# A change to a kernel

A Trainium2 kernel in raw Bass. Each change is traced through the code before it is run; then its result is given, and at the end why.

## The inputs

The reference program's inputs, by name, type and shape:

~~~text
L0_attn_a_x: float32 [2, 1024, 128]
L0_attn_a_Wq: float32 [128, 128]
L0_attn_a_bq: float32 [128]
L0_attn_a_Wk: float32 [128, 128]
L0_attn_a_bk: float32 [128]
L0_attn_a_Wv: float32 [128, 128]
L0_attn_a_bv: float32 [128]
L0_attn_a_Wo: float32 [128, 128]
L0_attn_a_bo: float32 [128]
L0_attn_b_Wq: float32 [128, 128]
L0_attn_b_bq: float32 [128]
L0_attn_b_Wk: float32 [128, 128]
L0_attn_b_bk: float32 [128]
L0_attn_b_Wv: float32 [128, 128]
L0_attn_b_bv: float32 [128]
L0_attn_b_Wo: float32 [128, 128]
L0_attn_b_bo: float32 [128]
L0_ffn_gate_w: float32 [64, 128]
L0_ffn_gate_bias: float32 [64]
L0_ffn_eg_w: float32 [64, 64, 128]
L0_ffn_eu_w: float32 [64, 64, 128]
L0_ffn_ed_w: float32 [64, 128, 64]
L0_ffn_sg_w: float32 [128, 128]
L0_ffn_su_w: float32 [128, 128]
L0_ffn_sd_w: float32 [128, 128]
~~~

## The kernel

This version passes the check below. Parts that the changes do not touch are left out, as marked.

~~~python
from contextlib import ExitStack
import concourse.bass as bass
from concourse import mybir
F32 = mybir.dt.float32
BF16 = mybir.dt.bfloat16
F16 = mybir.dt.float16
I32 = mybir.dt.int32
U32 = mybir.dt.uint32
ACT = mybir.ActivationFunctionType
ALU = mybir.AluOpType
AX = mybir.AxisListType
P = 128
B, S, C = 2, 1024, 128
NT = B * S // P
TB = S // P
# ... lines 16 to 21 left out
SLOTS = 6
# ... lines 23 to 25 left out
HALF = P // 2
# ... lines 27 to 39 left out
def semaphore(nc, env, name):
    env.semaphores.append(nc.alloc_semaphore(name))
    return env.semaphores[-1]
def end_of_layer(nc, env, keep=0):
    nc.clear_and_free_semaphores(env.semaphores[keep:])
    nc.all_engine_barrier()
    env.semaphores = env.semaphores[:keep]
def load_group(sp, env, n, k):
    for slot, slots, *part in RUNS:
        for t, w in ((env.qs[k], 0), (env.ks[k], 1)):
            for half in range(2):
                rows = HALF * half + slot * HD
                sp.dma_start(t[rows:rows + slots * HD, :, :].rearrange("p j t -> p (j t)"),
                             env.stackn[w, n, part[w] * HD:(part[w] + slots) * HD,
                                        half * PAIR * S:(half + 1) * PAIR * S]).then_inc(env.loaded[k], 16)
def attend_full(nc, env, tag):
# ... lines 56 to 61 left out
    with ExitStack() as ctx:
        sb = lambda n, s, d: ctx.enter_context(nc.sbuf_tensor(f"{tag}_{n}", s, d))
        ps = lambda n, s, d: ctx.enter_context(nc.psum_tensor(f"{tag}_{n}", s, d))
        sem = lambda n: semaphore(nc, env, f"{tag}_{n}")
# ... lines 66 to 77 left out
        (v_ready, sc_done, red_done, m_step, turned, m_copied, max_ready,
         st_done, exp_done, pv_done, u_out, excess_ready, minus_ready, mx_set) = map(sem, (
# ... lines 80 to 84 left out
        raw = [flat(w[:, 0:TB, :]) for w in weights.raw]
        tiles = lambda a: a.rearrange("p (t c) -> p t c", t=TB)
# ... lines 87 to 91 left out
        send = env.sends[0]
# ... lines 93 to 144 left out
        def _(sp):
# ... lines 146 to 156 left out
            sp.wait_ge(env.stored[1], STORES)
# ... lines 158 to 167 left out
            for i in range(CUT_RING):
                sp.wait_ge(weights.stored[i], 16 * sum(stores_of(q) for q in range(i, len(PIECES), CUT_RING)))
        @block.gpsimd
        def _(pool):
# ... lines 172 to 193 left out
            rest_of(qkv_gpsimd(pool, env, v2, 1))
# ... lines 195 to 209 left out
                if nxt:
                    cut_max(n + 1)
            stages(stage)
# ... lines 213 to 218 stand in the diff
                i = 4 * blk + part
                kind, half, h = entries(n, blk)[part]
                jp, qt = blk // TB, blk % TB
                rows = slice(HALF * half, HALF * half + MAXROW)
# ... lines 223 to 232 left out
            def transposed(n, k, s, jp):
                qh, kc = s // TB, s % TB
                pe.wait_ge(exp_done, n * 2 * STEPS + 2 * s + jp + 1)
                for half in (1, 0):
                    rows = slice(HALF * half, HALF * half + KROWS)
                    mm = pe.matmul(st[jp][:, half, :], ks[k][rows, jp, kc * P:(kc + 1) * P],
# ... lines 239 to 310 left out
        def _(act):
            act.sem_inc(exp_done, FREE)
            def zero_rows(part):
                b, i = part // (ZERO_PARTS // B), part % (ZERO_PARTS // B)
                many = B * BLOCKS // ZERO_PARTS
# ... lines 316 to 337 left out
            def sums_out(n, half):
                act.wait_ge(pv_done, ONE + n * STEPS + TB * (half + 1))
# ... lines 340 to 383 left out
        def _(dve):
# ... lines 385 to 387 left out
            def reduce_block(n, k, blk):
                for part in range(4):
                    kind, half, h = entries(n, blk)[part]
# ... lines 391 to 425 left out
            dve.wait_ge(weights.low, len(PIECES))
# ... lines 427 to 435 left out
def attend_banded(nc, env, tag):
# ... lines 437 to 443 left out
    with ExitStack() as ctx:
        sb = lambda n, s, d: ctx.enter_context(nc.sbuf_tensor(f"{tag}_{n}", s, d))
        ps = lambda n, s, d: ctx.enter_context(nc.psum_tensor(f"{tag}_{n}", s, d))
        sem = lambda n: semaphore(nc, env, f"{tag}_{n}")
# ... lines 448 to 458 left out
        (v_ready, sc_done, red_done, m_step, turned, m_copied, max_ready,
         st_done, exp_done, pv_done, u_out) = map(sem, (
# ... lines 461 to 465 left out
        send = env.sends[0]
# ... lines 467 to 478 left out
        def _(sp):
# ... lines 480 to 487 left out
            def stage(r, k, nxt, nxt2):
                n = r * 3 + k
                if nxt2:
                    sp.wait_ge(st_done, ONE + n * 2 * STEPS)
                    sp.sem_inc(env.sp_passed, 1)
                    if n + 2 == G:
                        sp.wait_ge(env.stored[1], STORES)
# ... lines 495 to 499 left out
        def _(pool):
# ... lines 501 to 518 left out
            def stage(r, k, nxt, nxt2):
# ... lines 520 to 526 left out
                if n == 0:
                    rest_of(norm_of_batch_gpsimd(pool, env, n2))
                if nxt:
                    cut_max(n + 1, (k + 1) % 3)
                if n == G + 1:
                    rest_of(norm_of_batch_gpsimd(pool, env, n1))
# ... lines 533 to 538 stand in the diff
                first = 0 if qt else WIN
                rows = slice(HALF * pr, HALF * pr + MAXROW)
                pe.wait_ge(red_done, n * 2 * STEPS + 2 * qt + pr + 1)
                for h in range(2):
# ... lines 543 to 573 left out
            second, first = second_batch(), first_batch()
# ... lines 575 to 622 left out
        def _(act):
# ... lines 624 to 630 left out
            def second_batch():
                yield from norm_of_batch_scalar(act, env, n2, bank)
                yield from qkv_scalar(act, env, v2, bank, 1)
                for i in range(2):
                    act.wait_ge(v2.low_ready, 2 * i + 2)
                    act.wait_ge(v2.mid_ready, 2 * i + 2)
                    for g in range(G):
                        act.dma_start(env.stack[i, G + g].rearrange("s r t -> r s t"),
                                      v2.part[32 * g:32 * g + 32, i, :, :]).then_inc(env.stored[1], 16)
# ... lines 640 to 644 left out
            second, first = second_batch(), first_batch()
            copy_max(0)
            def stage(r, k, nxt, nxt2):
# ... lines 648 to 651 left out
                for s in range(STEPS):
# ... lines 653 to 661 left out
                    if s in (TB // 2, STEPS - 1):
                        half = 0 if s == TB // 2 else 1
                        act.wait_ge(pv_done, ONE + n * STEPS + TB // 2 * (half + 1))
                        act.copy(env.u[:, bass.ds(n, 1), half * CH:(half + 1) * CH].rearrange("p o c -> p (o c)"),
                                 pv[half][:, :]).then_inc(u_out, 1)
# ... lines 667 to 672 left out
        def _(dve):
# ... lines 674 to 683 left out
            second, first = second_batch(), first_batch()
# ... lines 685 to 717 left out
def start(nc, env, d):
    env.loaded = [semaphore(nc, env, f"A_loaded{i}") for i in range(3)]
    env.stored = [semaphore(nc, env, f"A_stored{b}") for b in range(B)]
    with ExitStack() as ctx:
        sem = lambda n: semaphore(nc, env, f"start_{n}")
        x_in, x1_in, projections_in, loaded, made, ones_set, keys_set, biased, first_stored = map(sem, (
# ... lines 724 to 726 left out
        second = env.second = norm_buffers(nc, ctx, env, "startln2", (
# ... lines 728 to 733 left out
        def load_half_group(eng, w):
            t = (env.qs, env.ks)[w][0]
            for slot, slots, *part in RUNS:
                for half in range(2):
                    rows = HALF * half + slot * HD
                    eng.dma_start(t[rows:rows + slots * HD, :, :].rearrange("p j t -> p (j t)"),
                                  env.stackn[w, 0, part[w] * HD:(part[w] + slots) * HD,
                                             half * PAIR * S:(half + 1) * PAIR * S]).then_inc(env.loaded[0], 16)
        @block.sync
        def _(sp):
# ... lines 744 to 761 left out
            sp.wait_ge(env.stored[0], STORES - 32)
# ... lines 763 to 863 left out
    env.wqk, env.bqk, env.wv, env.bv = a.wqk, a.bqk, a.wv, a.bv
def use_output(env, a):
    env.wo, env.bo = a.wo, a.bo
def banded_attention(nc, env, tag, held):
    env.stored = [semaphore(nc, env, f"{tag}_stored{b}") for b in range(B)]
    attend_banded(nc, env, tag + "att")
    end_of_layer(nc, env, held)
E, GROUPS, TOPG, TOPK = 64, 8, 4, 6
SHARED = 2
PAIRS = (E + SHARED) // 2
ROWS = SHARED + E
EXP_BITS = 0x7F800000
HALF_TOP = 2.0 ** 14
PIECE = 11
PIECES = [(i, j) for i in range(3) for j in range(0, PAIRS, PIECE)]
CUT_RING = 3
# ... lines 880 to 882 left out
def splitter(nc, ctx, env, d):
    sb = lambda n, s, t: ctx.enter_context(nc.sbuf_tensor(f"split_{n}", s, t))
    sem = lambda n: semaphore(nc, env, f"split_{n}")
    w = Env()
    w.raw = [sb(f"raw{q}", [P, PIECE, P], F32) for q in range(len(PIECES))]
    w.cut = [sb(f"cut{i}", [P, PIECE, 2, P], F16) for i in range(CUT_RING)]
# ... lines 889 to 892 left out
    w.raw_in = [sem(f"raw_in{q}") for q in range(len(PIECES))]
    w.stored = [sem(f"stored{i}") for i in range(CUT_RING)]
    w.topped, w.reduced, w.step, w.scaled, w.high, w.low = map(sem, ("topped", "reduced", "step", "scaled", "high", "low"))
    w.sources = [d[n].rearrange("p (j c) -> p j c", c=P) for n in ("wg", "wu", "wd")]
    return w
def split_load(sp, w, wave):
    for q in WAVES[wave]:
        i, j = PIECES[q]
        sp.dma_start(w.raw[q][:, :, :], w.sources[i][:, j:j + PIECE, :]).then_inc(w.raw_in[q], 16)
def split_tops(dve, w, part):
    for q in TOPS[part]:
        dve.wait_ge(w.raw_in[q], 16)
        dve.tensor_reduce(w.top[:, q:q + 1], w.raw[q][:, :, :].rearrange("p j c -> p (j c)"), AX.X, ALU.max,
                          apply_absolute_value=True).then_inc(w.topped, 1)
def pieces_of(n):
# ... lines 908 to 914 stand in the diff
        sp.wait_ge(w.low, q + 1)
        cut, stored = w.cut[q % CUT_RING], w.stored[q % CUT_RING]
        if i < 2:
            parts = cut[:, :, :, :].rearrange("p j a c -> p (j a c)").rearrange("p (a n) -> p a n", a=2)
            for a in range(2):
# ... lines 920 to 936 stand in the diff
    pool.wait_ge(w.reduced, 1)
    pool.wait_ge(w.step, 4)
def split_gpsimd(pool, w, n):
    for q in pieces_of(n):
# ... lines 941 to 951 stand in the diff
        pool.wait_ge(w.high, q + 1)
        pool.tensor_tensor(low, raw, high, ALU.subtract).then_inc(w.low, 1)
        pool.wait_ge(w.low, q + 1)
# ... lines 955 to 972 left out
def side_banks(nc, ctx, tag):
    return [ctx.enter_context(nc.psum_tensor(f"{tag}_side{i}", [P, CH], F32)) for i in range(3)]
def rest_of(parts):
    for _ in parts:
        pass
def out_buffers(nc, ctx, env, tag, xb=None):
# ... lines 979 to 981 left out
    o.att, o.attT = sb("att", [P, 2, C]), sb("attT", [P, 2, C])
    o.xb = xb or sb("xb", [P, TB, C])
    o.ut_done, o.rden_ready, o.att_ready, o.at_done, o.attT_ready, o.out_done, o.xb_ready, o.x_ready = (
        semaphore(nc, env, f"{tag}_{n}") for n in (
            "ut_done", "rden_ready", "att_ready", "at_done", "attT_ready", "out_done", "xb_ready", "x_ready"))
# ... lines 987 to 990 left out
def out_tensor(pe, env, o, bank, b):
    def turn(i):
        for h in range(2):
# ... lines 994 to 998 left out
            mm.then_inc(o.ut_done, 1)
# ... lines 1000 to 1031 left out
def out_vector(dve, env, o, bank, b, copies=False):
    def divide(i):
        heads = [bank[h][:, :].rearrange("p (h i) -> p h i", h=H) for h in range(2)]
        for h in range(2):
            dve.wait_ge(o.ut_done, 2 * i + h + 1)
# ... lines 1037 to 1069 left out
def out_by_tiles_tensor(pe, env, o, bank, b):
    def turn(t):
# ... lines 1072 to 1075 left out
        mm.then_inc(o.ut_done, 1)
# ... lines 1077 to 1104 left out
def out_by_tiles_vector(dve, env, o, bank, b):
    def divide(t):
        heads = bank[0][:, :].rearrange("p (h i) -> p h i", h=H)
        dve.wait_ge(o.ut_done, t + 1)
# ... lines 1109 to 1131 left out
def norm_buffers(nc, ctx, env, tag, tiles=None):
# ... lines 1133 to 1137 left out
    n.step, n.var_ready, n.root_ready, n.xn_ready, n.turned, n.copied = (semaphore(nc, env, f"{tag}_{x}") for x in (
        "step", "var_ready", "root_ready", "xn_ready", "turned", "copied"))
    return n
def norm_of_batch_vector(dve, env, n, b, bank=None):
# ... lines 1142 to 1182 left out
def norm_of_batch_scalar(act, env, n, bank, slots=NORM_SLOTS):
# ... lines 1184 to 1189 left out
def norm_of_batch_tensor(pe, env, n, bank, slots=NORM_SLOTS):
# ... lines 1191 to 1198 left out
def route_buffers(nc, ctx, env, tag, tiles=None):
# ... lines 1200 to 1204 left out
    q.lg_done, q.sig_ready, q.step, q.masked_ready, q.inv_ready, q.weighted_ready, q.kept = (
        semaphore(nc, env, f"{tag}_{n}") for n in (
# ... lines 1207 to 1216 left out
def route_tensor(pe, env, n, q, bank, slots=ROUTE_SLOTS):
# ... lines 1218 to 1225 left out
def route_scalar(act, env, n, q, bank, b, copies=True, slots=ROUTE_SLOTS):
# ... lines 1227 to 1238 left out
def route_gpsimd(pool, env, n, q, send, b):
# ... lines 1240 to 1244 left out
    for c in range(2):
        tiles = slice(4 * c, 4 * c + 4)
# ... lines 1247 to 1255 left out
def route_vector(dve, env, n, q, send, lows=None):
# ... lines 1257 to 1296 left out
    for c in range(send.tiles // 4):
        tiles = slice(4 * c, 4 * c + 4)
        dve.wait_ge(n.xn_ready, 4 * c + 4)
        dve.tensor_copy(send.row[:, tiles, 0:C], n.xn[:, tiles, :]).then_inc(send.high_ready, 1)
        yield
    if lows is not None:
        for c in range(send.tiles // 4):
            tiles = slice(4 * c, 4 * c + 4)
# ... lines 1305 to 1338 left out
def send_buffers(nc, ctx, tag, tiles, row=None):
    sb = lambda n, s, t=F32: ctx.enter_context(nc.sbuf_tensor(f"{tag}_{n}", s, t))
    send = Env()
    send.tiles = tiles
    send.row = sb("row", [P, TB, 2 * C], F16) if row is None else row
    send.place, send.weighted = sb("place", [P, TB, E]), sb("weighted", [P, TB, E])
    send.top, send.index, send.weight = sb("top", [P, TB, 8]), sb("index", [P, TB, 8], I32), sb("weight", [P, TB, 8])
    send.count, send.blocks, send.ends = sb("count", [P, E], I32), sb("blocks", [P, E]), sb("ends", [P, E])
    send.jump, send.below, send.under = sb("jump", [P, E]), sb("below", [P, 1]), send.blocks
    send.back, send.within = sb("back", [P, TB, 8], I32), send.count[:, :].rearrange("p (t k) -> p t k", t=TB)
    send.row_f, send.expert = sb("row_f", [1, P]), sb("expert", [1, P], I32)
    return send
def dispatch_semaphores(nc, env, tag, send):
    (send.high_ready, send.low_ready, send.counted, send.step, send.over_ready, send.ranked, send.below_ready,
     send.turned, send.place_ready, send.index_ready, send.expert_ready, send.back_ready) = (semaphore(nc, env, f"{tag}_{n}") for n in (
# ... lines 1354 to 1377 left out
def dispatch_vector(dve, env, q, send, bank):
# ... lines 1379 to 1414 left out
    done(dve.tensor_scalar(send.row_f[:, :], bank[1][0:1, E:E + P], float(E - 1), float(HALF), ALU.min, ALU.mult))
# ... lines 1416 to 1424 left out
    dve.tensor_tensor(back, back, within, ALU.bitwise_or).then_inc(send.back_ready, 1)
    dve.wait_ge(send.back_ready, 1)
    yield
# ... lines 1428 to 1443 stand in the diff
def qkv_buffers(nc, ctx, env, tag, tiles=None):
    sb = lambda n, s, t: ctx.enter_context(nc.sbuf_tensor(f"{tag}_{n}", s, t))
    v = Env()
    v.rest, v.part = tiles or (sb("rest", [P, 3, CH], F32), sb("part", [P, 2, 3, S], BF16))
    v.mm_done, v.high_ready, v.rest_ready, v.mid_ready, v.low_ready, v.v_done, v.v_out = (
        semaphore(nc, env, f"{tag}_{x}") for x in (
# ... lines 1450 to 1473 left out
def qkv_scalar(act, env, v, bank, b):
    def high(k):
# ... lines 1476 to 1490 left out
def store_stacks(sp, env, v, b, which=(0, 1), first_stored=None):
# ... lines 1492 to 1498 left out
def qkv_vector(dve, env, v, bank, b, lows=True):
# ... lines 1500 to 1506 left out
    def low(k):
# ... lines 1508 to 1524 left out
    low(0)
    rest(2)
    yield
    low(1)
    rest(3)
    yield
    low(2)
    yield
    low(3)
# ... lines 1534 to 1536 left out
def qkv_gpsimd(pool, env, v, b):
    for k, (i, c) in enumerate(QK):
        pool.wait_ge(v.rest_ready, k + 1)
        pool.wait_ge(v.mid_ready, k + 1)
        pool.tensor_tensor(v.part[:, i, LOW[i], c * CH:(c + 1) * CH], v.rest[:, k % 3, :],
                           v.part[:, i, MID[i], c * CH:(c + 1) * CH], ALU.subtract).then_inc(v.low_ready, 1)
# ... lines 1543 to 1549 stand in the diff
def gather_tile(pool, env, j, rows, done, slots=range(SLOTS)):
    for k in slots:
        pool.indirect_dma_start(rows[:, k, :], None, env.slots_out[j // TB], bass.IndirectOffsetOnAxis(
            ap=env.sends[j // TB].back[:, j % TB, k:k + 1].bitcast(U32), axis=0)).then_inc(done, 16)
def combine_tile(dve, env, j, rows, step, before, done):
    for k in range(SLOTS):
        if k:
            dve.wait_ge(step, before + k)
        dve.scalar_tensor_tensor(env.x[:, j, :], rows[:, k, :], env.sends[j // TB].weight[:, j % TB, k:k + 1],
                                 env.x[:, j, :], ALU.mult, ALU.add).then_inc(done if k == SLOTS - 1 else step, 1)
def experts(nc, env, tag, last):
    N = sum(QUADS)
    BOTH = sum(TILES_SENT)
    D = PAIRS_OF_EXPERTS
    LAG = 3
    place = lambda i: (0, i) if i < QUADS[0] else (1, i - QUADS[0])
    with ExitStack() as ctx:
        sb = lambda n, s, t: ctx.enter_context(nc.sbuf_tensor(f"{tag}_{n}", s, t))
        ps = lambda n, s, t: ctx.enter_context(nc.psum_tensor(f"{tag}_{n}", s, t))
        sem = lambda n: semaphore(nc, env, f"{tag}_{n}")
        spare = [env.queries[:, i, :, :].rearrange("p j t -> p (j t)") for i in range(3)]
        first, shared_w = sb("first", [P, 4, E * HALF], F16), sb("shared", [P, 6, P], F16)
        second = env.u[:, :, :].rearrange("p n t -> p (n t)").bitcast(F16)
        second_w = second.rearrange("p (q n) -> p q n", q=4)
        all_in = sb("rows_in", [P, X_RING, 2, CH], F16)
        rows_in = [all_in[:, i, :, :] for i in range(X_RING)]
        wide, narrow = sb("wide", [P, 2, CH], F32), sb("narrow", [P, 4, CH], F16)
        sil, hid = ([wide[:, w, i * CH // 2:(i + 1) * CH // 2].rearrange("p (j c) -> p j c", j=4) for i in range(2)] for w in range(2))
        parts = [narrow[:, i, :].rearrange("p (j a c) -> p j a c", j=4, a=2) for i in range(2)]
        turned = [narrow[:, 2 + i, :] for i in range(2)]
        rows_out = [env.vn[:, 2 * i:2 * i + 2, :, :].rearrange("p n t c -> p (n t c)") for i in range(OUT_RING)]
        rows_back = [sb(f"rows_back{i}", [P, SLOTS, C], F32) for i in range(BACK_RING)]
        under = sb("under", [P, E], F32)
        pair_w = sb("pairs", [P, CB_RING, 2, P], F16)
        comb = narrow[:, 0, :].bitcast(F32).rearrange("p (t e) -> p t e", t=TB // 2)
        all_cb, all_hid = sb("cb", [P, CB_RING, CH], F32), sb("d_hid", [P, 3, CH], F32)
        cb, d_hid = [all_cb[:, i, :] for i in range(CB_RING)], [all_hid[:, i, :] for i in range(3)]
        combT = all_cb[0:E, CB_RING - 1, :]
# ... lines 1588 to 1590 left out
        ident_h = sb("ident_h", [P, P], F16)
        shared_sil, shared_hid = spare[1].bitcast(F32)[:, 0:CH], spare[1].bitcast(F32)[:, CH:2 * CH]
        shared_high, shared_low = ([spare[2].bitcast(F16)[:, (2 * w + i) * CH:(2 * w + i + 1) * CH] for i in range(2)] for w in range(2))
# ... lines 1594 to 1599 left out
        flip = [bank[i][:, :].bitcast(F16)[:, 0:CH] for i in range(2)]
        (first_in, second_in, shared_in, gu_done, sil_ready, hid_ready, high_ready, low_ready, flipped, turned_ready,
         y_done) = map(sem, ("first_in", "second_in", "shared_in", "gu_done", "sil_ready", "hid_ready", "high_ready",
                                    "low_ready", "flipped", "turned_ready", "y_done"))
        y_out = [sem(f"y_out{i}") for i in range(2)]
        (s_gate, s_up, s_sil, s_hid, s_high, s_low, s_down, s_added, ident_ready, extracted, combine_step, combined,
         out_done) = map(sem, ("s_gate", "s_up", "s_sil", "s_hid", "s_high", "s_low", "s_down", "s_added", "ident_ready",
                               "extracted", "combine_step", "combined", "out_done"))
        (comb_ready, comb_turned, comb_copied, comb_stored, d_gate, d_up, d_sil_ready, d_up_ready, d_hid_ready,
         d_high_ready, d_low_of_vector, d_low_of_pool, d_down, sum_ready, back_done, added) = map(sem, (
            "comb_ready", "comb_turned", "comb_copied", "comb_stored", "d_gate", "d_up", "d_sil_ready",
            "d_up_ready", "d_hid_ready", "d_high_ready", "d_low_of_vector", "d_low_of_pool", "d_down", "sum_ready",
            "back_done", "added"))
        pairs_in = [sem(f"pairs_in{i}") for i in range(CB_RING)]
        cb_in = [sem(f"cb_in{i}") for i in range(CB_RING)]
# ... lines 1615 to 1621 stand in the diff
                     norm_buffers(nc, ctx, env, tag + "ln", (tiles(spare[1].bitcast(F32)), spare[2].bitcast(F32))),
                     route_buffers(nc, ctx, env, tag + "rt", (tiles(d_hid[0]), tiles(d_hid[1]), tiles(marks[:, 0:CH]),
                                                              tiles(marks[:, CH:2 * CH]), tiles(more[:, 0:CH]),
                                                              tiles(more[:, CH:2 * CH]))))
        sends = env.sends
        dispatch_semaphores(nc, env, tag + "ds", sends[1])
        if not last:
            n2, v2 = norm_buffers(nc, ctx, env, tag + "qln", (tiles(env.u[:, 0, :]), env.u[:, 1, :])), qkv_buffers(nc, ctx, env, tag + "qkv", (
# ... lines 1630 to 1633 left out
        def wait_for_low(engine, q):
            if q < TAKES_OVER:
                engine.wait_ge(d_low_of_vector, q + 1)
            else:
                engine.wait_ge(d_low_of_pool, q - TAKES_OVER + 1)
        @block.sync
        def _(sp):
            def load_quad(i):
                b, g = place(i)
                if g == 0:
                    sp.wait_ge(env.scattered[b], ALL_SENT[b])
# ... lines 1645 to 1647 left out
                                       env.slots_in[b][g * CH:(g + 1) * CH, :]).then_inc(rows_loaded[i % X_RING], 16)
            for i in range(2):
                for h in range(2):
                    sp.dma_start(shared_w[:, 2 * i + h, :],
# ... lines 1652 to 1668 stand in the diff
                    sp.dma_start(cb[p % CB_RING][HALF * e:HALF * e + HALF, :],
                                 env.comb_d[p, e:e + 1, :].to_broadcast([HALF, CH])).then_inc(cb_in[p % CB_RING], 16)
            if last:
                rows = env.out.rearrange("b s c -> (b s) c").rearrange("(t p) c -> p t c", p=P)
# ... lines 1673 to 1679 left out
            else:
                store_stacks(sp, env, v2, 0)
                sp.wait_ge(env.stored[0], STORES)
                load_group(sp, env, 0, 0)
        @block.tensor
        def _(pe):
            of_block = {}
            def weights_of(i):
                b, g = place(i)
                many = 4 * GROUPS_OF_QUADS[g]
                blocks = range(4 * i, 4 * i + many)
                f = g - FIXED
                handles = [pe.alloc_register(f"{tag}_expert{j}") for j in blocks]
                pe.load(handles, sends[b].expert[0:1, 4 * f:4 * f + many])
                for j, h in zip(blocks, handles):
                    of_block[j] = pe.snap(h, donate=True, min_val=0, max_val=(E - 1) * HALF)
            def weights(t, a, i, j):
                b, g = place(i)
                if g < FIXED:
                    return t[:, 2 * a:2 * a + 2, (4 * g + j) * HALF:(4 * g + j + 1) * HALF]
                return t[:, 2 * a:2 * a + 2, bass.ds(of_block[4 * i + j], HALF)]
            def gate_up(i):
                b, g = place(i)
                if i == QUADS[0]:
                    pe.wait_ge(sends[1].expert_ready, 1)
# ... lines 1705 to 1710 left out
                for j in range(4):
                    high, low = (weights(first, a, i, j) for a in range(2))
                    to = gu[i % 2][:, j * P:(j + 1) * P].rearrange("p (g c) -> p g c", g=2)
                    rows = slice(j * P, (j + 1) * P)
                    pe.matmul(to, x[:, 0, rows], high, start=True, stop=False)
                    pe.matmul(to, x[:, 0, rows], low, start=False, stop=False)
                    mm = pe.matmul(to, x[:, 1, rows], high, start=False, stop=True)
                mm.then_inc(gu_done, 1)
            def turn(i):
# ... lines 1720 to 1723 left out
                for j in range(4):
                    mm = pe.transpose(flip[i % 2][:, j * P:(j + 1) * P],
                                      parts[i % 2][:, j, :, :].rearrange("p a c -> p (a c)"), ident_h[:, :])
# ... lines 1727 to 1733 stand in the diff
                for j in range(4):
                    high, low = (weights(second_w, a, i, j) for a in range(2))
                    to, rows = y[i % 2][:, j * P:(j + 1) * P].rearrange("p (q c) -> p q c", q=2), turned[i % 2][:, j * P:(j + 1) * P]
                    pe.matmul(to, rows, high, start=True, stop=False)
                    mm = pe.matmul(to, rows, low, start=False, stop=True)
                mm.then_inc(y_done, 1)
            def shared(c):
# ... lines 1741 to 1748 left out
                for i, done in enumerate((s_gate, s_up)):
                    high, low = shared_w[:, 2 * i, :], shared_w[:, 2 * i + 1, :]
                    pe.matmul(gu[i][:, :], high, env.xh[:, cs], start=True, stop=False)
                    pe.matmul(gu[i][:, :], high, env.xl[:, cs], start=False, stop=False)
                    pe.matmul(gu[i][:, :], low, env.xh[:, cs], start=False, stop=True).then_inc(done, 1)
            def shared_back(c):
# ... lines 1755 to 1758 left out
                for t in range(4):
                    to, rows = y[c % 2][:, t * P:(t + 1) * P], slice(t * P, (t + 1) * P)
                    pe.matmul(to, shared_high[c % 2][:, rows], shared_w[:, 4, :], start=True, stop=False)
                    pe.matmul(to, shared_high[c % 2][:, rows], shared_w[:, 5, :], start=False, stop=False)
                    mm = pe.matmul(to, shared_low[c % 2][:, rows], shared_w[:, 4, :], start=False, stop=True)
                mm.then_inc(s_down, 1)
            def before():
# ... lines 1766 to 1768 left out
                yield from dispatch_tensor(pe, env, q1, sends[1], bank)
# ... lines 1770 to 1773 left out
            def dense_gate_up(q):
# ... lines 1775 to 1779 left out
                w = [first[:, i, 2 * q * HALF:(2 * q + 2) * HALF] for i in range(4)]
# ... lines 1781 to 1786 left out
                pe.matmul(up(q)[:, :], w[1], env.xl[:, cs], start=False, stop=False)
                pe.matmul(up(q)[:, :], w[3], env.xh[:, cs], start=False, stop=True).then_inc(d_up, 1)
            def dense_down(q):
# ... lines 1790 to 1796 stand in the diff
                wait_for_low(pe, q)
                pe.matmul(acc[:, :], pair_w[:, q % CB_RING, 0, :], d_low[q % 3], start=False, stop=q == D - 1, **skip).then_inc(d_down, 1)
            def after():
                if not last:
                    yield from norm_of_batch_tensor(pe, env, n2, bank)
                    yield from qkv_tensor(pe, env, n2, v2, bank)
            rest_of(before())
# ... lines 1804 to 1813 left out
            for i in range(N + 3):
# ... lines 1815 to 1818 left out
                if i >= 3:
                    down(i - 3)
            behind = after()
            for q in range(D + LAG):
                if q < D:
                    dense_gate_up(q)
                if q > TAKES_OVER:
# ... lines 1826 to 1829 left out
            rest_of(behind)
            pe.wait_ge(sum_ready, 1)
            if not last:
# ... lines 1833 to 1837 left out
        def _(act):
# ... lines 1839 to 1844 left out
            def high_part(i):
# ... lines 1846 to 1848 left out
                act.copy(parts[i % 2][:, :, 0, :], hid[i % 2][:, :, :]).then_inc(high_ready, 1)
# ... lines 1850 to 1854 left out
            def evict(i):
                act.wait_ge(y_done, i + 1)
                if i >= OUT_RING:
                    act.wait_ge(stored[i % OUT_RING], 16 * (i // OUT_RING))
                act.copy(rows_out[i % OUT_RING], y[i % 2][:, :]).then_inc(y_out[i % 2], 1)
            def store(i):
                b, g = place(i)
                act.wait_ge(y_out[i % 2], i // 2 + 1)
                act.dma_start(env.slots_out[b][g * CH:(g + 1) * CH, :].rearrange("(p a) c -> p a c", p=P),
                              rows_out[i % OUT_RING].rearrange("p (a c) -> p a c", a=4)).then_inc(stored[i % OUT_RING], 16)
# ... lines 1865 to 1917 left out
            act.wait_ge(d_down, D)
            act.activation(sums, acc[:, :], ACT.Identity, scale=env.unscale[:, 4:5]).then_inc(sum_ready, 1)
            if not last:
                act.wait_ge(env.stored[0], STORES)
                load_group(act, env, 1, 1)
        @block.vector
        def _(dve):
# ... lines 1925 to 1937 left out
            def evict(i):
                dve.wait_ge(y_done, i + 1)
                if i >= OUT_RING:
                    dve.wait_ge(stored[i % OUT_RING], 16 * (i // OUT_RING))
                dve.tensor_copy(rows_out[i % OUT_RING], y[i % 2][:, :]).then_inc(y_out[i % 2], 1)
            def extract(b, i):
                send, t, k = sends[b], i // SLOTS, i % SLOTS
                if i or b:
                    dve.wait_ge(extracted, TB * SLOTS * b + i)
                dve.scalar_tensor_tensor(under[:, :], send.place[:, t, :], send.top[:, t, k:k + 1], send.weighted[:, t, :],
                                         ALU.is_equal, ALU.mult, accum_out=send.weight[:, t, k:k + 1]).then_inc(extracted, 1)
            def combine(j):
                dve.wait_ge(gathered[j % BACK_RING], 16 * SLOTS * (j // BACK_RING + 1))
                if j % TB == 0:
                    dve.wait_ge(extracted, SLOTS * sum(TILES_SENT[:j // TB + 1]))
                combine_tile(dve, env, j, rows_back[j % BACK_RING], combine_step, (SLOTS - 1) * j, combined)
# ... lines 1954 to 1988 left out
            def dense_times_weight(q):
                dve.wait_ge(cb_in[q % CB_RING], 32 * (q // CB_RING + 1))
# ... lines 1991 to 1993 left out
                dve.tensor_tensor(d_hid[q % 3], up(q)[:, :], cb[q % CB_RING], ALU.mult).then_inc(d_hid_ready, 1)
# ... lines 1995 to 2000 left out
            def after():
                if not last:
# ... lines 2003 to 2005 left out
            rest_of(before())
# ... lines 2007 to 2012 left out
            for i in range(N + 4):
# ... lines 2014 to 2018 left out
                    evict(i - 4)
                if i < N:
                    b, g = place(i)
# ... lines 2022 to 2045 stand in the diff
            xs = env.x[:, NT - 4:NT, :].rearrange("p t c -> p (t c)")
            dve.tensor_tensor(xs, xs, bank[0][:, :], ALU.add).then_inc(added, 1)
        @block.gpsimd
        def _(pool):
            def gather(j, slots=range(SLOTS)):
                if 0 in slots:
                    if j == TB:
                        pool.wait_ge(sends[1].back_ready, 1)
                    if j % TB == 0:
                        for r in range(OUT_RING):
                            pool.wait_ge(stored[r], 16 * stores_before(QUADS[0] if j < TB else N, r))
# ... lines 2057 to 2061 left out
                if q >= 3:
                    pool.wait_ge(d_down, q - 2)
                pool.tensor_tensor(d_low[q % 3], d_hid[q % 3], d_high[q % 3],
                                   ALU.subtract).then_inc(d_low_of_pool, 1)
# ... lines 2066 to 2078 stand in the diff
            for q in range(TAKES_OVER, D):
                dense_low(q)
                if q > TAKES_OVER:
                    for _ in range(2):
                        next(behind, None)
                i = q - (D - TILES_SENT[1] * SLOTS)
                if i >= 0:
# ... lines 2086 to 2091 stand in the diff
    with ExitStack() as ctx:
        sb = lambda n, s, t: ctx.enter_context(nc.sbuf_tensor(n, s, t))
        env.semaphores = []
        env.x = sb("x_res", [P, NT, C], F32)
        env.ident = sb("ident", [P, P], F32)
        env.ident16 = sb("ident16", [P, P], BF16)
        env.masks = [sb(f"mask{i}", [P, 2 * BAND], BF16) for i in range(2)]
        env.gate = sb("gate_w", [P, E], F32)
        env.gate_bias = sb("gate_b", [P, E], F32)
        env.fresh = sb("fresh", [P, TB, E], BF16)
        env.fresh_groups = sb("fresh_g", [P, TB, GROUPS], BF16)
        env.minus_half = sb("minus_half", [P, TB], F32)
        env.unscale = sb("unscale", [P, 6], F32)
        env.zero = sb("zero", [P, 2 * C], F16)
        env.ones, env.before = sb("ones", [P, P], BF16), sb("before", [P, P], BF16)
        env.ones_row = sb("ones_row", [P, E], F32)
        env.expert_row = sb("expert_row", [P, E], BF16)
        env.offset_row, env.big = sb("offset_row", [P, E], F32), sb("big", [P, P], BF16)
        env.number_i, env.number = sb("number_i", [P, 1], I32), sb("number", [P, 1], F32)
        env.a, env.b = Env(), Env()
        for tag, a in (("a", env.a), ("b", env.b)):
            a.tag = tag
            a.wqk = sb(tag + "_wqk", [P, 2, C], F32)
            a.bqk = sb(tag + "_bqk", [P, 2], F32)
            a.wv = sb(tag + "_wv", [P, C], F32)
            a.bv = sb(tag + "_bv", [P, C], F32)
            a.wo = sb(tag + "_wo", [P, C], F32)
            a.bo = sb(tag + "_bo", [P, C], F32)
        b_loaded = [ctx.enter_context(nc.semaphore(f"B_loaded{i}")) for i in range(3)]
        env.sp_passed, env.pool_passed = (ctx.enter_context(nc.semaphore(n)) for n in ("sp_passed", "pool_passed"))
        env.zeroed = ctx.enter_context(nc.semaphore("zeroed"))
        env.queries = sb("qs", [P, 3, PAIR, S], BF16)
        env.qs = [env.queries[:, i, :, :] for i in range(3)]
        env.ks = [sb(f"ks{i}", [P, PAIR, S], BF16) for i in range(3)]
        env.sources, env.out = d, out
        env.u = sb("u", [P, NG, S], F32)
        env.vn = sb("vn", [P, NG, TB, HG * HD], F32)
        env.vg = [sb(f"vg{i}", [P, TB, HG, VW], F32) for i in range(3)]
# ... lines 2130 to 2137 stand in the diff
        env.slots_out = [nc.dram_tensor(f"slots_out{b}", [QUADS[b] * CH, C], F32).ap() for b in range(B)]
        env.xhl = sb("xhl", [P, 2, B * S], F16)
        env.xh, env.xl = env.xhl[:, 0, :], env.xhl[:, 1, :]
        env.sends = [send_buffers(nc, ctx, "send0", TILES_SENT[0])]
        env.expert_i = env.sends[0].count
# ... lines 2143 to 2151 left out
        env.sends.append(send_buffers(nc, ctx, "send1", TILES_SENT[1], env.qs[0].rearrange("p j t -> p (j t)").bitcast(F16).rearrange(
            "p (t c) -> p t c", t=TB)))
        env.stored = [semaphore(nc, env, f"M1_stored{b}") for b in range(B)]
        env.loaded = b_loaded
# ... lines 2156 to 2160 left out
        banded_attention(nc, env, "B", len(env.semaphores))
        experts(nc, env, "M2ex", True)
        end_of_layer(nc, env)
def lay_out(np, inputs):
    get = lambda n: np.asarray(inputs["L0_" + n])
    by_width = lambda a: a.reshape(-1, G, HG, HD).transpose(0, 1, 3, 2).reshape(-1, C)
# ... lines 2167 to 2172 left out
        d[w + "bqk"] = np.stack([by_width(get(f"attn_{w}_bq"))[0], by_width(get(f"attn_{w}_bk"))[0]], 1)
        d[w + "wv"], d[w + "wo"] = wv, wo
        d[w + "bv"], d[w + "bo"] = get(f"attn_{w}_bv"), get(f"attn_{w}_bo")
    rows = lambda experts, shared: np.concatenate([shared, experts.reshape(-1, C)], 0)
# ... lines 2177 to 2182 stand in the diff
    return {n: np.ascontiguousarray(a) for n, a in d.items()}
def kernel(**inputs):
    import numpy as np
# ... lines 2186 to 2189 left out
    for name, a in lay_out(np, inputs).items():
        arrays[f"in_{name}_dram"] = a
        d[name] = nc.dram_tensor(f"in_{name}_dram", a.shape, mybir.dt.from_np(a.dtype), kind="ExternalInput").ap()
    out = nc.dram_tensor("out_0_dram", (B, S, C), F32, kind="ExternalOutput").ap()
# ... lines 2194 to 2196 left out
~~~

## The check

Each version is built for the chip and then run in the instruction-level simulator with its race detector on. The run must end, and the outputs must be finite and agree with the reference within bounds. A version can fail by a data race, a semaphore race, a deadlock, NaN or inf, wrong values, a read of memory that it has not written, or a refusal by the build. The simulator fills memory that was never written with NaN and refuses most reads of bytes that still belong to an earlier tile. The race detector takes semaphore waits and drains, with what follows from them, as order. Queue order serves between TensorE's matmuls and transposes, except in the row-tile case below; on another engine it does not order a compute instruction's write after an earlier compute instruction's read, whatever the distance. It also counts as data races, when nothing orders them, two engines on one PSUM bank and 32-partition quadrant, reads included; two matmuls from different row tiles of one tiling mode into one bank and quadrant; and two Pool instructions in which different Q7 cores both read or both write the same 16 partitions, the cores being counted from each operand's start partition. A wait on an engine's compute instruction covers its earlier compute instructions. Most reads of SBUF or PSUM bytes last written under another tensor's name are refused, padding included.

## Change 1, to the kernel above

~~~diff
--- before.py
+++ after.py
@@ -213,6 +213,7 @@
             rest_of(norm_of_batch_gpsimd(pool, env, n1))
             rest_of(route_gpsimd(pool, env, n1, q1, send, 0))
             weigh_gpsimd(pool, q1, send)
+            rest_of(scatter_rows(pool, env, send, 0, range(ROWS_AHEAD)))
         @block.tensor
         def _(pe):
             def score(n, k, blk, part):
@@ -533,6 +534,7 @@
             stages(stage)
             rest_of(route_gpsimd(pool, env, n1, q1, send, 0))
             weigh_gpsimd(pool, q1, send)
+            rest_of(scatter_rows(pool, env, send, 0, range(ROWS_AHEAD)))
         @block.tensor
         def _(pe):
             def scores(n, k, qt, pr):
@@ -908,7 +910,7 @@
     return range(PER_STAGE * n, min(PER_STAGE * n + PER_STAGE, len(PIECES)))
 def stores_of(q):
     i, j = PIECES[q]
-    return 2 if i < 2 else 17 + (j == 0)
+    return 2 if i < 2 else 2 + (j == 0)
 def split_sync(sp, env, w, n):
     for q in pieces_of(n):
         i, j = PIECES[q]
@@ -920,17 +922,15 @@
                 sp.dma_start(env.first_d[:, 2 * a + i, 2 * j:2 * j + 2 * PIECE, :].rearrange("p e c -> p (e c)"),
                              parts[:, a, :]).then_inc(stored, 16)
             continue
+        parts = cut[:, :, :, :].rearrange("p j a c -> p (j a c)").rearrange("p (q j c) -> p q j c", q=4, c=HALF)
         if j == 0:
-            sp.dma_start(env.shared_d, cut[:, 0, :, :].rearrange("p a c -> p (a c)")).then_inc(stored, 16)
+            sp.dma_start(env.shared_d.rearrange("p (q c) -> p q c", q=4), parts[:, :, 0, :]).then_inc(stored, 16)
         skip = 1 if j == 0 else 0
-        sp.dma_start(env.pairs_d[:, j + skip - 1:j + PIECE - 1, :, :], cut[:, skip:PIECE, :, :]).then_inc(stored, 16)
         for e in range(2):
-            for a in range(2):
-                rows = cut[HALF * e:HALF * e + HALF, skip:PIECE, a, :].rearrange("p j (q c) -> p q j c", q=2)
-                for half in range(2):
-                    for q in range(2):
-                        sp.dma_start(env.second_d[HALF * half:HALF * half + HALF, 2 * a + q, j + skip - 1:j + PIECE - 1, e, :],
-                                     rows[:, q, :, :]).then_inc(stored, 16)
+            many = PIECE - skip
+            to = PAIRS_OF_EXPERTS * e + j + skip - 1
+            sp.dma_start(env.second_d[:, :, to:to + many, :].rearrange("p q e c -> p q (e c)"),
+                         parts[HALF * e:HALF * e + HALF, :, skip:PIECE, :].rearrange("p q j c -> p q (j c)")).then_inc(stored, 16)
 def split_largest(pool, w):
     pool.wait_ge(w.topped, len(PIECES))
     pool.partition_all_reduce(w.alltop[:, :], w.top[:, :], P, bass.bass_isa.ReduceOp.max).then_inc(w.reduced, 1)
@@ -941,11 +941,15 @@
         i = PIECES[q][0]
         if q >= CUT_RING:
             pool.wait_ge(w.stored[q % CUT_RING], 16 * sum(stores_of(m) for m in range(q % CUT_RING, q, CUT_RING)))
-        raw, high, low = w.raw[q][:, :, :], w.cut[q % CUT_RING][:, :, 0, :], w.cut[q % CUT_RING][:, :, 1, :]
         if i < 2:
             raw = w.raw[q][:, :, :].rearrange("p j c -> p (j c)")
             parts = w.cut[q % CUT_RING][:, :, :, :].rearrange("p j a c -> p (j a c)").rearrange("p (a n) -> p a n", a=2)
             high, low = parts[:, 0, :], parts[:, 1, :]
+        else:
+            raw = w.raw[q][:, :, :].rearrange("p j (h c) -> p h j c", h=2)
+            parts = w.cut[q % CUT_RING][:, :, :, :].rearrange("p j a c -> p (j a c)").rearrange(
+                "p (a h j c) -> p a h j c", a=2, h=2, c=HALF)
+            high, low = parts[:, 0, :, :, :], parts[:, 1, :, :, :]
         pool.tensor_scalar(raw, raw, w.scale[:, i:i + 1], None, ALU.mult).then_inc(w.scaled, 1)
         pool.wait_ge(w.scaled, q + 1)
         pool.tensor_copy(high, raw).then_inc(w.high, 1)
@@ -1428,16 +1432,17 @@
 BLOCKS = 112
 QUADS = (28, 22)
 TILES_SENT = (TB, TB // 2)
+ROWS_AHEAD = 3
 FIXED = E // 4
 BIG = 32768.0
 ZERO_PARTS = 2 * (NG - 1)
-def scatter_rows(pool, env, send, b):
+def scatter_rows(pool, env, send, b, which):
     pool.wait_ge(env.zeroed, 16 * ZERO_PARTS)
-    if b:
+    if b or 0 in which:
         pool.wait_ge(send.index_ready, 1)
         pool.wait_ge(send.low_ready, send.tiles // 4)
-    for t in range(send.tiles):
-        for k in range(SLOTS):
+    for i in which:
+        for t, k in ((i // SLOTS, i % SLOTS),):
             pool.indirect_dma_start(env.slots_in[b], bass.IndirectOffsetOnAxis(
                 ap=send.index[:, t, k:k + 1].bitcast(U32), axis=0), send.row[:, t, :], None).then_inc(env.scattered[b], 16)
             yield
@@ -1543,7 +1548,7 @@
         yield
 X_RING, OUT_RING, BACK_RING = 5, 4, 3
 CB_RING = 5
-TAKES_OVER = 6
+TAKES_OVER = 9
 GROUPS_OF_QUADS = {16: 6, 22: 6}
 ALL_SENT = tuple(16 * t * SLOTS for t in TILES_SENT)
 PAIRS_OF_EXPERTS = E // 2
@@ -1615,7 +1620,6 @@
         rows_loaded = [sem(f"rows_loaded{i}") for i in range(X_RING)]
         stored = [sem(f"rows_stored{i}") for i in range(OUT_RING)]
         gathered = [sem(f"gathered{i}") for i in range(BACK_RING)]
-        env.scattered = [sem(f"scattered{b}") for b in range(B)]
         tiles = lambda a: a.rearrange("p (t c) -> p t c", t=TB)
         marks, more = d_hid[2].bitcast(BF16), wide[:, 0, :].bitcast(BF16)
         o, n1, q1 = (out_buffers(nc, ctx, env, tag + "o", tiles(all_cb[:, 0:2, :].rearrange("p i c -> p (i c)"))),
@@ -1652,17 +1656,22 @@
                                  env.first_d[:, 2 * h + i, 0:SHARED, :].rearrange("p e c -> p (e c)")).then_inc(shared_in, 16)
             sp.dma_start(shared_w[:, 4:6, :].rearrange("p a c -> p (a c)"), env.shared_d).then_inc(shared_in, 16)
             sp.dma_start(first[:, :, :], env.first_d[:, :, SHARED:ROWS, :].rearrange("p q e c -> p q (e c)")).then_inc(first_in, 16)
-            pairs = env.second_d.rearrange("p q j e c -> p (q j e c)")
-            sp.dma_start(second[:, 0:E * P], pairs[:, 0:E * P]).then_inc(second_in, 16)
-            sp.wait_ge(o.ut_done, TB)
-            sp.dma_start(second[:, E * P:2 * E * P], pairs[:, E * P:2 * E * P]).then_inc(second_in, 16)
+            pairs = env.second_d.rearrange("p q e c -> p (q e c)")
+            for part in range(2):
+                if part:
+                    sp.wait_ge(o.ut_done, TB)
+                for half in range(2):
+                    sp.dma_start(second[HALF * half:HALF * half + HALF, part * E * P:(part + 1) * E * P],
+                                 pairs[:, part * E * P:(part + 1) * E * P]).then_inc(second_in, 16)
             for i in range(N):
                 load_quad(i)
             sp.wait_ge(comb_stored, 16)
             for p in range(D):
                 if p >= CB_RING:
                     sp.wait_ge(d_down, p - CB_RING + 1)
-                sp.dma_start(pair_w[:, p % CB_RING, :, :], env.pairs_d[:, p, :, :]).then_inc(pairs_in[p % CB_RING], 16)
+                for e in range(2):
+                    sp.dma_start(pair_w[HALF * e:HALF * e + HALF, p % CB_RING, :, :].rearrange("p a (q c) -> p (a q) c", q=2),
+                                 env.second_d[:, :, 2 * p + e, :]).then_inc(pairs_in[p % CB_RING], 16)
                 if p >= CB_RING:
                     sp.wait_ge(d_hid_ready, p - CB_RING + 1)
                 for e in range(2):
@@ -1727,7 +1736,7 @@
                 mm.then_inc(flipped, 1)
             def down(i):
                 if i == 0:
-                    pe.wait_ge(second_in, 32)
+                    pe.wait_ge(second_in, 64)
                 pe.wait_ge(turned_ready, i + 1)
                 if i >= 2:
                     pe.wait_ge(y_out[i % 2], i // 2)
@@ -1790,7 +1799,7 @@
                 skip = dict(skip_group_check=True)
                 if q == 0:
                     pe.wait_ge(y_out[0], (N + 1) // 2)
-                pe.wait_ge(pairs_in[q % CB_RING], 16 * (q // CB_RING + 1))
+                pe.wait_ge(pairs_in[q % CB_RING], 32 * (q // CB_RING + 1))
                 pe.wait_ge(d_high_ready, q + 1)
                 pe.matmul(acc[:, :], pair_w[:, q % CB_RING, 0, :], d_high[q % 3], start=q == 0, stop=False, **skip)
                 pe.matmul(acc[:, :], pair_w[:, q % CB_RING, 1, :], d_high[q % 3], start=False, stop=False, **skip)
@@ -2022,24 +2031,24 @@
                     for j in range(2 * g, 2 * g + 2):
                         if j < TILES_SENT[b] * SLOTS:
                             extract(b, j)
-                if i >= QUADS[0] + 10 and (i - QUADS[0] - 10) % 3 == 0:
-                    combine((i - QUADS[0] - 10) // 3)
+                if i >= QUADS[0] + 12 and (i - QUADS[0] - 12) % 3 == 0:
+                    combine((i - QUADS[0] - 12) // 3)
             behind = after()
             for q in range(D):
                 dense_times_up(q)
                 dense_times_weight(q)
                 if 1 <= q <= TAKES_OVER:
                     dense_low(q - 1)
-                if q in (3, 6):
-                    combine(TB - 2 + (q > 3))
-                if q == 6 and not last:
+                if q in (2, 5, 8):
+                    combine(TB - 3 + q // 3)
+                if q == 8 and not last:
                     for r in range(OUT_RING):
                         dve.wait_ge(stored[r], 16 * stores_before(N, r))
                 if q > TAKES_OVER:
                     for _ in range(2):
                         next(behind, None)
-                if q in (15, 21, 27):
-                    combine(TB + (q - 15) // 6)
+                if q in (17, 23, 29):
+                    combine(TB + (q - 17) // 6)
             rest_of(behind)
             combine(BOTH - 1)
             dve.wait_ge(back_done, 1)
@@ -2066,13 +2075,13 @@
             def after():
                 if not last:
                     yield from norm_of_batch_gpsimd(pool, env, n2)
-            rows = scatter_rows(pool, env, sends[0], 0)
+            rows = scatter_rows(pool, env, sends[0], 0, range(ROWS_AHEAD, TB * SLOTS))
             for _ in range(14):
                 next(rows)
             rest_of(norm_of_batch_gpsimd(pool, env, n1))
             rest_of(rows)
             weigh_gpsimd(pool, q1, sends[1])
-            rest_of(scatter_rows(pool, env, sends[1], 1))
+            rest_of(scatter_rows(pool, env, sends[1], 1, range(TILES_SENT[1] * SLOTS)))
             for j in range(TB):
                 gather(j)
             behind = after()
@@ -2086,6 +2095,7 @@
                     gather(TB + i // SLOTS, range(i % SLOTS, i % SLOTS + 1))
             rest_of(behind)
 def moe_semaphores(nc, env, tag):
+    env.scattered = [semaphore(nc, env, f"{tag}_scattered{b}") for b in range(B)]
     env.xh_ready, env.xl_ready = ([semaphore(nc, env, f"{tag}_{n}{b}") for b in range(B)] for n in ("xh_ready", "xl_ready"))
 def transformer(nc, d, out):
     env = Env()
@@ -2130,8 +2140,7 @@
         env.stack = nc.dram_tensor("stack", [2, NG, 3, HD * HG, S], BF16).ap()
         env.stackn = env.stack.rearrange("w n s (d j) t -> w n (s d) (j t)", d=HD)
         env.first_d = nc.dram_tensor("first", [P, 4, ROWS, HALF], F16).ap()
-        env.second_d = nc.dram_tensor("second", [P, 4, E // 2, 2, HALF], F16).ap()
-        env.pairs_d = nc.dram_tensor("pairs", [P, E // 2, 2, P], F16).ap()
+        env.second_d = nc.dram_tensor("second", [HALF, 4, E, HALF], F16).ap()
         env.comb_d = nc.dram_tensor("comb", [E // 2, 2, CH], F32).ap()
         env.shared_d = nc.dram_tensor("shared", [P, 2 * P], F16).ap()
         env.slots_in = [nc.dram_tensor(f"slots_in{b}", [BLOCKS * P, 2 * C], F16).ap() for b in range(B)]
@@ -2177,6 +2186,8 @@
     d["wg"] = rows(get("ffn_eg_w"), get("ffn_sg_w")).T
     d["wu"] = rows(get("ffn_eu_w"), get("ffn_su_w")).T
     down = rows(get("ffn_ed_w").transpose(0, 2, 1), get("ffn_sd_w").T)
+    order = [0, 1] + [SHARED + PAIRS_OF_EXPERTS * e + j for j in range(PAIRS_OF_EXPERTS) for e in range(2)]
+    down = down.reshape(ROWS, HALF, C)[order]
     d["wd"] = down.reshape(PAIRS, P, C).transpose(1, 0, 2).reshape(P, -1)
     d["gate"] = get("ffn_gate_w").T
     d["gate_bias"] = get("ffn_gate_bias")
~~~

### Trace

1. The hunks, in order.
- attend_full and attend_banded, Pool: append `scatter_rows(pool, env, send, 0, range(ROWS_AHEAD))`; touches `slots_in[0]`, `send.index`, `send.row`, `env.zeroed`, `env.scattered[0]`.
- `stores_of`: down pieces count `2 + (j == 0)`.
- `split_sync`: new view `parts`; stores to `shared_d` and the new `second_d`; the `pairs_d` store is gone.
- `split_gpsimd`: for `i == 2`, `raw`, `high` and `low` become views `p h j c`.
- `ROWS_AHEAD = 3`; `scatter_rows` takes `which`, waits under `b or 0 in which`.
- `TAKES_OVER` 6 to 9.
- `env.scattered` leaves `experts`.
- experts, SP: `second` loaded by four DMAs; `pair_w` by two DMAs from `second_d`.
- PE: `second_in` wait 64; `pairs_in` wait 32 per lap.
- DVE: `combine` schedule shifted.
- experts, Pool: scatters 3..47, then batch 1.
- `moe_semaphores` allocates `env.scattered`.
- `second_d` becomes `[64, 4, 64, 64]`; `pairs_d` removed.
- `lay_out` permutes the rows of `down`.

2. Store counts. `PAIRS` = 33, `PIECES` has 9 entries, q = 6, 7, 8 have `i == 2` with j = 0, 11, 22. The new code issues one `shared_d` store when j = 0 and two `second_d` stores: 3, 2, 2, matching `stores_of`. Ring 0 holds q = 0, 3, 6: the final wait is 16 × (2 + 2 + 3) = 112, and 7 DMAs increment it. Pool's wait before q = 6 is 16 × 4 = 64, the full count of the stores issued so far. No wait was removed with the old block: `sp.wait_ge(w.low, q + 1)` stays.

3. Layout of `cut`. A row holds 11 × 2 × 128 = 2816 elements. Pool writes it as `(a h j c)` = 2 × 2 × 11 × 64; SP reads it as `(q j c)` = 4 × 11 × 64, so q = 2a + h. `raw`, `high` and `low` are all `[P, 2, 11, 64]` in SBUF, legal for Pool, with partitions from dim 0 only. `raw` has three free dims with steps 64, 128, 1. High and low together cover all 2816 elements, so no unwritten bytes are stored. The shared store `parts[:, :, 0, :]` gives columns (a, h, c) = (a, 128 columns), the order of the old `(a c)`.

4. Expert index. `order` puts expert 32e + j at position 2 + 2j + e, so pair j + 1, partition half e. The store index is `to = 32e + j + skip - 1`. Piece j = 0: skip 1, pairs 1..10 go to 32e + 0..9. Piece j = 11: pairs 11..21 go to 32e + 10..20. Piece j = 22: pairs 22..32 go to 32e + 21..31. So `second_d[r, q, x, c]` holds expert x for all 64 values, each written once. The `(e c)` and `(j c)` merges are contiguous, shapes `[64, 4, many × 64]` on both sides. `lay_out` uses `PAIRS_OF_EXPERTS`, a module constant.

5. Load of `second`. Old `second_d` held on both halves index (q, j, e, c) with expert 2j + e, which is (q, expert, c). The new `pairs` is `[64, 16384]` in that same order; `E * P` = 8192, two parts, two halves, each 64 partitions. Same bytes land in `second`. Part 0 issues at once and part 1 after `o.ut_done >= TB`, over the same column ranges as before. Four DMAs give 64, and `pe.wait_ge(second_in, 64)` is the full count.

6. Load of `pair_w`. Destination `[64, (a q), 64]` on half e, source `second_d[:, :, 2p + e, :]`, `[64, 4, 64]`: expert 2p + e, columns (h, c), as the old pair layout. For p = 31 the index is 63, in bounds. Can the second lap fill `pairs_in`? Slot 0: p = 0 gives 32; p = 5 issues only after `d_down >= 1`, which follows PE's wait for 32 at q = 0. At q = 31, slot 1, the wait is 32 × 7 = 224 from p = 1, 6, ..., 31. The counts agree. The order of the `second_d` stores before these reads comes from the waits on `weights.stored[i]` in attend_full and the layer barrier.

7. `combine` indices. N = 50; i runs to 53; i = 40, 43, 46, 49, 52 give combine 0..4. q = 2, 5, 8 give 5, 6, 7. q = 17, 23, 29 give 8, 9, 10; the last is 11. Each tile is combined once, in order.

8. Deadlock between DVE and Pool in the dense loop? Pool gathers slot i = q − 8 after `dense_low(q)`. With `TAKES_OVER` = 9 the loop begins at q = 9, so i begins at 1. Slot 0 of tile 8 (i = 0, q = 8) is never gathered: with `TAKES_OVER` = 6 the loop included q = 8. Tile 8 gets slots 1..5 at q = 9..13, five DMAs. Between `for j in range(TB): gather(j)` and the loop stands only `behind = after()`, and the loop body is printed in full, so no other line gathers it.

9. The count on `gathered[8 % 3 = 2]`. Tiles 2 and 5 give 192; tile 8 gives 80, total 272. `combine(8)` waits for 16 × 6 × 3 = 288. More increments on ring 2 come only from tile 11, i = 18..23, q = 26..31. Can Pool reach q = 26? DVE stops at q = 17 after `dense_times_weight(17)`, so `d_hid` for q = 18 is never produced. Pool's `dense_low(18)` reads `d_hid[0]` and `d_high[0]` of q = 18; its wait on them is in left-out lines. The printed `pool.wait_ge(d_down, q - 2)` also blocks it: at q = 20 it needs `d_down >= 18`, at q = 21 `d_down >= 19`, which needs `dense_down(18)` and its `d_high_ready >= 19`, derived from `d_hid` of q = 18. Pool cannot reach q = 26, and DVE waits for ever.

10. What is met before the hang? The skipped call is the one with `0 in slots`, so `pool.wait_ge(sends[1].back_ready, 1)` and the waits on `stored[r]` for N are skipped too. At q = 9 Pool gathers slot 1 of tile 8 from `slots_out[1]` with `sends[1].back` into `rows_back[2]`. Is it ordered anyway? `dense_low(9)` waits `d_down >= 7`, so `dense_down(6)` is done, which used DVE's `dense_low(6)` at q = 7. That is after DVE's `before()` (so `back` is covered) and after `combine(6)` at q = 5, hence after `combine(5)` reading `rows_back[2]`. For `slots_out[1]`: `dense_low(9)` needs `d_hid` of q = 9, made by DVE after q = 8. DVE waits at q = 8 on `stored[r]` for `stores_before(N, r)` when `not last`. In the first experts call this closes the read, given Pool's left-out wait on the q = 9 operands. In the last call DVE has no such wait at q = 8, but the first call (`not last`) hangs before that is reached.

11. Early scatter. In attention Pool waits `env.zeroed`, `index_ready` and `low_ready` before rows 0..2; the producers of these are in left-out lines. 3 + 45 = 48 DMAs make `ALL_SENT[0]` = 768. Where `moe_semaphores` is called relative to `end_of_layer` is left out; `xh_ready` is allocated by the same function. In experts the waits on `index_ready` and `low_ready` are skipped since `0 in range(3, 48)` is false and b = 0; the layer barrier orders those reads.

12. Weighing. The certain fault is the missing gather of slot 0 of tile 8: `gathered[2]` stops at 272 of 288, and DVE blocks in `combine(8)` on every schedule in the first experts call. A race on `slots_out[1]` through the skipped waits is covered there by DVE's wait at q = 8, as far as the printed lines show, and an earlier fault in the early scatter rests on unseen lines. The forecast is a deadlock.

Verdict before the run: it deadlocks (chance of passing: 3 in 100).

### Result

The version deadlocked.

~~~text
DeadlockException: Deadlock detected!
simulate(): machine quiescent with 39 timeline(s) still parked — deadlock:
  Core 0: DVE waits for PL, PL waits for ACT, ACT waits for DVE.
  Core 0: DVE is stuck at I-11316 (EventS
~~~

## Trying a fix

Steps 8 and 9 found it: DVE waits for Pool's gather count (272 of 288), Pool for ACT, ACT for DVE. The message is cut after I-11316. The repair must issue slot 0 of tile 8 with its guards before slots 1 to 5, keeping TAKES_OVER = 9.

~~~diff
--- before.py
+++ after.py
@@ -2086,4 +2086,5 @@
                 gather(j)
             behind = after()
+            gather(TB, range(TAKES_OVER - D + TILES_SENT[1] * SLOTS))
             for q in range(TAKES_OVER, D):
                 dense_low(q)
~~~

The new range is range(9 - 32 + 24), so slot 0 is gathered once and tile 8 reaches 288. The guards on back_ready and stored return as well. Any ring wait there likely needs combine(5), which DVE runs at q = 2 without Pool's dense loop, so no cycle appears. Tiles 9 to 11 keep their schedule. The remaining risk is a fault in the early scatter, the new down layout or left-out code that follows TAKES_OVER, hidden so far by the hang. Chance of passing: 82 in 100.

The patched version passed the check.

The run confirms that the patched version passes the check; it was not run on a chip. It cures the fault: slot 0 of tile 8 is gathered once, with its guards, and nothing of the change is given up. Pool now meets those guards before `dense_low(9)`, so that subtraction cannot overlap the waits. The forecast's ring wait was a guess at left-out lines. No other printed place needs the same mend.

## Why change 1 failed

The rule comes from the code: `combine(j)` waits for `16 * SLOTS * (j // BACK_RING + 1)` on `gathered[j % BACK_RING]`, so all six slots of a tile must be issued. Before the change, `TAKES_OVER = 6` started Pool's loop below q = 8, where i = 0.

A chip would hang too (not run): the wait cannot be met, a cause named in the Trainium skill, "Debugging Trainium Hangs".

The trace in hindsight. The forecast was right. Step 8 decided it by finding the missing gather, and step 9 supplied the count; both hold.

Step 9 left Pool's stopping point to left-out lines; the message shows Pool waiting for ACT, which fits `dense_low(18)`. Step 10 rested on left-out lines for DVE's `before()` and Pool's operand waits, and step 11 for the producers of `index_ready` and `low_ready`. The patched version keeps the early scatter, so the check accepts it. The skipped waits of step 10 on `back_ready` and `stored[r]` are back, because the restored slot 0 call carries them.

To carry over. When a change moves the first trip of a loop, list the indices that the body derives from the loop variable by a fixed offset and check that the first one is still issued. Then recount the semaphore total that the consumer waits for.
